# A change to a kernel

A Trainium2 kernel in raw Bass. Each change is traced through the code before it is run; then its result is given, and at the end why.

## The inputs

From the reference program:

~~~python
kernel_name = 'mk_macaron_d1_jaxref_r4_7463c1'
~~~

The reference program's inputs, by name, type and shape:

~~~text
L0_attn_x: float32 [4, 1024, 256]
L0_attn_Wq: float32 [256, 256]
L0_attn_bq: float32 [256]
L0_attn_Wk: float32 [256, 256]
L0_attn_bk: float32 [256]
L0_attn_Wv: float32 [256, 256]
L0_attn_bv: float32 [256]
L0_attn_Wo: float32 [256, 256]
L0_attn_bo: float32 [256]
L0_attn_J_attn: float32 [16, 16, 16]
L0_attn_lambda_attn: float32 []
L0_ffn_Wg: float32 [256, 8]
L0_ffn_W_in: float32 [8, 256, 1024]
L0_ffn_W_out: float32 [8, 512, 256]
~~~

## The kernel

This version passes the check below. Parts that the changes do not touch are left out, as marked.

~~~python
from contextlib import ExitStack
import concourse.bass as bass
from concourse import mybir
F32 = mybir.dt.float32
F32R = mybir.dt.float32r
BF16 = mybir.dt.bfloat16
I32 = mybir.dt.int32
ALU = mybir.AluOpType
ACT = mybir.ActivationFunctionType
AX = mybir.AxisListType
P = 128
BATCH, SEQ, D = 4, 1024, 256
TOK = BATCH * SEQ
NT = TOK // P
KD = D // P
EXP, TOPK, FF = 8, 2, 512
CAP = 1280
ST = CAP // P
KF = FF // P
ROW = D + 1
NOWHERE = 1 << 20
LN_EPS = 1e-5
CHUNKS = [(0, 512), (512, 512), (1024, 256)]
class Kit:
    def __init__(self, nc, ctx):
        self.nc, self.ctx = nc, ctx
        self.kept = {}
        self.steps, self.step_sems = {}, {}
    def step_sem(self, name):
        if name not in self.step_sems:
            self.step_sems[name] = self.sem(name)
        return self.step_sems[name]
    def part(self, eng):
        eng.sem_inc(self.step_sem("parted"), 1)
    def sb(self, name, shape, dt=F32, ctx=None):
        return (ctx or self.ctx).enter_context(self.nc.sbuf_tensor(name, shape, dt))
    def ps(self, name, shape, ctx=None, dt=F32):
        return (ctx or self.ctx).enter_context(self.nc.psum_tensor(f"{name}_psum", shape, dt))
    def sems_again(self, prefix, names):
        if prefix not in self.kept:
            self.kept[prefix] = self.sems(prefix, names)
        else:
            with self.nc.Block() as block:
                @block.sync
                def _(sp):
                    for sem in self.kept[prefix]:
                        sp.sem_clear(sem)
        return self.kept[prefix]
    def sem(self, name):
        return self.ctx.enter_context(self.nc.semaphore(name))
    def sems(self, prefix, names):
        return [self.sem(f"{prefix}_{n}") for n in names.split()]
def chain(kit, eng, sem):
    def link(ins):
        kit.steps[sem] = kit.steps.get(sem, 0) + 1
        ins.then_inc(kit.step_sem(sem), 1)
        eng.wait_ge(kit.step_sem(sem), kit.steps[sem])
    return link
def loop_chain(kit, eng, sem, i, steps):
    start = kit.steps.get(sem, 0)
    def link(ins):
        link.done += 1
        ins.then_inc(kit.step_sem(sem), 1)
        eng.wait_ge(kit.step_sem(sem), i * steps + (start + link.done))
    link.done = 0
    return link
def loop_done(kit, sem, link, trips, steps):
    assert link.done == steps
    kit.steps[sem] = kit.steps.get(sem, 0) + trips * steps
def constants(kit):
    nc = kit.nc
# ... lines 72 to 82 left out
    }
    return c
MASKED = -1e38
HEADS, HD = 16, 16
GH = 4
NG = HEADS // GH
HP = 32
PACK = 6 * HD
KT = SEQ // P
QC = 512
def empty_slots(eng, c, disp, e, sem):
    eng.dma_start(disp.rearrange("(q j) c -> q (j c)", j=ST)[bass.ds(e * P, P), :], c["blank"][:]).then_inc(sem, 16)
def tile_stats(nc, c, t):
    return nc.vector.bn_stats(c["stats"][:].rearrange("p t s -> p (t s)")[:, bass.ds(t * 6, 6)], c["x"][:, bass.ds(t * D, D)])
def build_constants(kit, c, x_dram, wg_dram, disp):
    nc = kit.nc
    stats_done, wg_in, blank_ready = kit.sems("const", "stats_done wg_in blank_ready")
    c["emptied"] = kit.sem("emptied")
    x_in = kit.sems("const_x_in", "0 1 2 3")
    rank_i = c["rank_i"]
    with nc.Block() as block:
        @block.sync
        def _(sp):
            xv = x_dram.rearrange("(t p) d -> p t d", p=P)
            for q in range(4):
                n = NT // 4
                sp.dma_start(c["x"][:, q * n * D:(q + 1) * n * D].rearrange("p (t d) -> p t d", d=D),
                             xv[:, q * n:(q + 1) * n, :]).then_inc(x_in[q], 16)
            sp.dma_start(c["wg"][:], wg_dram.rearrange("(k p) e -> p k e", p=P)).then_inc(wg_in, 16)
            sp.wait_ge(blank_ready, 2)
            for e in range(EXP):
                empty_slots(nc.sync, c, disp, e, c["emptied"])
            sp.wait_ge(wg_in, 16)
        @block.vector
        def _(dve):
            for q in range(4):
                dve.wait_ge(x_in[q], 16)
                with nc.vector.Fori(0, NT // 4 // 4) as i:
                    for u in range(4):
                        tile_stats(nc, c, i * 4 + (q * NT // 4 + u)).then_inc(stats_done, 1)
            dve.wait_ge(stats_done, NT)
        @block.gpsimd
        def _(pool):
            link = chain(kit, pool, "pool_step")
            nc.gpsimd.memset(c["blank"][:], 0.0).then_inc(blank_ready, 1)
            pool.wait_ge(blank_ready, 1)
            nc.gpsimd.memset(c["blank"][:].rearrange("p (j c) -> p j c", c=ROW)[:, :, D].bitcast(I32),
                             NOWHERE).then_inc(blank_ready, 1)
            for name, v in (("ident", 0.0), ("ident_bf", 0.0), ("before_bf", 1.0), ("ones_bf", 1.0),
                            ("mask", 0.0)):
                link(nc.gpsimd.memset(c[name][:], v))
            for name in ("ident", "ident_bf"):
                link(nc.gpsimd.affine_select(out=c[name][:], in_=c[name][:], compare_op=ALU.not_equal, fill=1.0,
                                             base=0, pattern=[[-1, P]], channel_multiplier=1))
            link(nc.gpsimd.affine_select(out=c["before_bf"][:], in_=c["before_bf"][:], compare_op=ALU.is_ge, fill=0.0,
                                         base=-1, pattern=[[1, P]], channel_multiplier=-1))
            link(nc.gpsimd.affine_select(out=c["mask"][:, QC - P:], in_=c["mask"][:, QC - P:], compare_op=ALU.is_ge,
                                         fill=MASKED, base=0, pattern=[[-1, P]], channel_multiplier=1))
            link(nc.gpsimd.iota(rank_i[:], pattern=[[-1, EXP]], base=EXP, channel_multiplier=0))
            link(nc.gpsimd.tensor_copy(c["rank"][:], rank_i[:]))
# ... lines 143 to 158 left out
NIN, NOUT = KD * 2 * FF, KF * D
W_PARTS = [(z * NIN // 2, (z + 1) * NIN // 2) for z in range(2)] + [(NIN, NIN + NOUT)]
def expert_weights(kit, ctx, r):
    sb = lambda n, dt=F32: kit.sb(f"e{r}_{n}", [P, NIN + NOUT], dt, ctx)
    return {"raw": sb("w_raw"), "hi": [sb(f"w_hi{u}", F32R) for u in range(2)], "lo": [sb(f"w_lo{u}", F32R) for u in range(2)]}
def load_weights(eng, weights, w_in_dram, w_out_dram, e, sem):
    eng.dma_start(weights["raw"][:, 0:NIN].rearrange("p (k f) -> p k f", k=KD),
                  w_in_dram.rearrange("e (k p) f -> p (e k) f", p=P)[:, bass.ds(e * KD, KD), :]).then_inc(sem, 16)
    eng.dma_start(weights["raw"][:, NIN:].rearrange("p (k d) -> p k d", k=KF),
                  w_out_dram.rearrange("e (k p) d -> p (e k) d", p=P)[:, bass.ds(e * KF, KF), :]).then_inc(sem, 16)
def route(kit, c, r, w_in_dram, w_out_dram, disp, ydram, gates, weights):
    nc, x, wg = kit.nc, c["x"], c["wg"]
    U = 8
    NCH, R = NT // U, 4
    with ExitStack() as ctx:
# ... lines 174 to 201 left out
        with nc.Block() as block:
            @block.sync
            def _(sp):
                load_weights(nc.sync, weights, w_in_dram, w_out_dram, 0, w_loaded)
                if r == 0:
                    zero = c["blank"][:].rearrange("p (j c) -> p j c", c=ROW)[:, 0:8, 0:D]
                    for q in range(TOPK * NT // 8):
                        sp.dma_start(ydram[q * 8 * P:(q + 1) * 8 * P, :].rearrange("(p j) c -> p j c", p=P),
                                     zero).then_inc(zeroed, 16)
                    sp.wait_ge(zeroed, 16 * (TOPK * NT // 8))
            @block.gpsimd
            def _(pool):
                link = chain(kit, pool, "pool_step")
                for k in range(TOPK):
                    link(nc.gpsimd.iota(rows4[:, :, k, D].bitcast(I32), pattern=[[P, NT]], base=k * TOK, channel_multiplier=1))
                pool.wait_ge(c["emptied"], 16 * EXP * (r + 1))
                for ch in range(NCH):
                    pool.wait_ge(dest_ready, ch + 1)
                    pool.wait_ge(row_kept, U + (ch + 1) * U)
                    if ch:
                        pool.wait_ge(sent1, 16 * ch * U)
                    for k, sent in enumerate((sent0, sent1)):
                        for u in range(U):
                            at = (ch * TOPK + k) * U + u
                            nc.gpsimd.indirect_dma_start(
                                disp, bass.IndirectOffsetOnAxis(ap=dest_i[:, at:at + 1], axis=0),
                                rows4[:, ch * U + u, k, :], None, bounds_check=EXP * CAP - 1, oob_is_err=False).then_inc(sent, 16)
                for sent in (sent0, sent1):
                    pool.wait_ge(sent, 16 * NT)
            @block.vector
            def _(dve):
# ... lines 233 to 289 left out
                STEPS = 33
# ... lines 291 to 313 left out
            def _(act):
                act.wait_ge(root_ready, 1)
                nc.scalar.activation(rstd[:], tmp[2][:], ACT.Sqrt).then_inc(root_done, 1)
                act.sem_inc(logits_done, R)
                with nc.scalar.Fori(0, NCH) as i:
                    for u in range(U):
                        t = i * U + u
                        act.wait_ge(tposed, t + 1 + U)
                        act.wait_ge(logits_done, t + 1)
                        nc.scalar.copy(xnT[u % R][:].rearrange("p k q -> p (k q)"), tp[u % R][:, 0:D]).then_inc(xnT_ready, 1)
                        nc.scalar.copy(rows[:, bass.ds(t * (TOPK * ROW), TOPK * ROW)].rearrange("p (k c) -> p k c", k=TOPK)[:, :, 0:D],
                                       stage[u][:].unsqueeze(1).to_broadcast([P, TOPK, D])).then_inc(row_kept, 1)
                    act.wait_ge(centred, i + 2)
                    nc.scalar.activation(prob[:], prob[:], ACT.Exp).then_inc(powered, 1)
                act.wait_ge(w_loaded, 32)
                nc.scalar.copy(weights["hi"][0][:], weights["raw"][:]).then_inc(w_split, 1)
            @block.tensor
            def _(pe):
                pe.sem_inc(xnT_ready, R)
                pe.sem_inc(centred, 1)
                def transposes(t, u):
                    pe.wait_ge(normed, t + 1)
                    pe.wait_ge(xnT_ready, t + 1)
                    for k in range(KD):
                        last = nc.tensor.transpose(tp[u % R][:, k * P:(k + 1) * P], stage[u][:, k * P:(k + 1) * P], c["ident"][:])
                    last.then_inc(tposed, 1)
                def project(t, u):
                    pe.wait_ge(xnT_ready, t + R + 1)
                    for k in range(KD):
                        last = nc.tensor.matmul(lg[:, u, :], xnT[u % R][:, k, :], wg[:, k, :], start=(k == 0), stop=(k == KD - 1))
                    last.then_inc(logits_done, 1)
                with nc.tensor.Fori(0, NCH) as i:
# ... lines 346 to 348 left out
                    for u in range(U):
                        if u + 2 < U:
                            transposes(i * U + u + 2, u + 2)
                        project(i * U + u, u)
                    pe.wait_ge(hot_ready, i + 1)
                    nc.tensor.matmul(within, c["before_bf"][:], hot_bf[:], start=True, stop=False)
# ... lines 355 to 361 left out
def experts(kit, c, r, w_in_dram, w_out_dram, disp, next_disp, ydram, spare, weights):
    nc = kit.nc
    with ExitStack() as ctx:
# ... lines 365 to 384 left out
        NC, NW = len(CHUNKS), len(W_PARTS)
# ... lines 386 to 388 left out
        RB = len(res)
        sent_in = lambda q, n: len([m for m in range(n) if m % RB == q])
        BODY = 2 * ST
        SENT = sent_in(0, BODY) * 16
        assert all(sent_in(q, BODY) * 16 == SENT for q in range(RB))
        m_ = lambda u, ci, f: (u * NC + ci) * KF + f
        def in_turn(eng, body):
            with eng.Fori(0, EXP // 2 - 1) as i:
                body(i, 0, True)
                body(i, 1, True)
            body(EXP // 2 - 1, 0, True)
            body(EXP // 2 - 1, 1, False)
        with nc.Block() as block:
            @block.sync
            def _(sp):
                sp.sem_inc(w_rest, NW)
                disp_v = disp.rearrange("(q j) c -> q (j c)", j=ST)
                def load_slots(e, u):
                    sp.dma_start(slots[u][:], disp_v[bass.ds(e * P, P), :]).then_inc(slots_in[u], 16)
                def load_next(e, u, first=False):
                    sp.wait_ge(w_rest, e * NW)
                    load_weights(nc.sync, weights, w_in_dram, w_out_dram, e, w_loaded)
                    if not first:
                        sp.wait_ge(slots_free, e)
                    load_slots(e, u)
                load_slots(0, 0)
                def empty_next(e):
                    if next_disp is not None:
                        empty_slots(nc.sync, c, next_disp, e, c["emptied"])
                load_next(1, 1, first=True)
                with nc.sync.Fori(0, EXP // 2 - 1) as i:
                    load_next(i * 2 + 2, 0)
                    empty_next(i * 2)
                    load_next(i * 2 + 3, 1)
                    empty_next(i * 2 + 1)
                for e in range(EXP - 2, EXP):
                    empty_next(e)
# ... lines 426 to 566 left out
                def transposes(e, u, tile, ci):
                    c0, n = CHUNKS[ci]
                    if ci == 0:
                        pe.wait_ge(slots_in[u], (tile + 1) * 16)
                    pe.wait_ge(s_lo_done, e * NC + ci + 1)
                    for j in range(n // P):
                        for k in range(KD):
                            at = (c0 // P + j) * ROW + k * P
                            last = nc.tensor.transpose(tp[:, k, j * P:(j + 1) * P], slots[u][:, at:at + P], c["ident"][:])
                    last.then_inc(s_tposed, 1)
# ... lines 577 to 624 left out
def combine(kit, c, r, ydram, gates, out_dram, proj=None):
    nc, x = kit.nc, c["x"]
    U, NB = 4, 4
    with ExitStack() as ctx:
# ... lines 629 to 632 left out
        with nc.Block() as block:
            @block.sync
            def _(sp):
                yv = ydram.rearrange("(k t p) d -> p k t d", k=TOPK, p=P)
                def load(s, u):
                    for k in range(TOPK):
                        sp.dma_start(y[u][:, k, :, :], yv[:, k, bass.ds(s * U, U), :]).then_inc(y_in[u], 16)
                def store(s):
                    if out_dram is not None:
                        sp.dma_start(out_dram.rearrange("(t p) d -> p t d", p=P)[:, bass.ds(s * U, U), :],
                                     x[:].rearrange("p (t d) -> p t d", d=D)[:, bass.ds(s * U, U), :]).then_inc(stored, 16)
                for u in range(NB):
                    load(u, u)
                if proj is not None:
                    load_projections(sp, proj)
                with nc.sync.Fori(0, NT // U // NB - 1) as i:
                    for u in range(NB):
                        s = i * NB + u
                        sp.wait_ge(mixed, (s + 1) * U)
                        load(s + NB, u)
                        store(s)
                for s in range(NT // U - NB, NT // U):
                    sp.wait_ge(mixed, (s + 1) * U)
                    store(s)
                if out_dram is not None:
                    sp.wait_ge(stored, NT // U * 16)
            @block.gpsimd
            def _(pool):
                if proj is not None:
                    nc.gpsimd.memset(proj["raw"][:, PROJ_W:], 0.0).then_inc(proj["j_zero"], 1)
                with nc.gpsimd.Fori(0, NT // U // NB) as i:
                    for u in range(NB):
                        s = i * NB + u
                        pool.wait_ge(scaled, (s + 1) * U)
                        kit.part(pool)
                        xs = x[:, bass.ds(s * (U * D), U * D)]
                        nc.gpsimd.tensor_tensor(xs, xs, y[u][:, 0, :, :].rearrange("p t d -> p (t d)"), ALU.add).then_inc(first, 1)
            @block.vector
            def _(dve):
                with nc.vector.Fori(0, NT // U // NB) as i:
                    for u in range(NB):
                        s = i * NB + u
                        dve.wait_ge(y_in[u], (i + 1) * 16 * TOPK)
                        dve.wait_ge(first, s + 1)
                        for v in range(U):
                            t = s * U + v
                            xt = x[:, bass.ds(t * D, D)]
                            nc.vector.scalar_tensor_tensor(xt, y[u][:, 1, v, :], gate(1, t), xt, ALU.mult, ALU.add).then_inc(mixed, 1)
                        if out_dram is None:
                            dve.wait_ge(mixed, (s + 1) * U)
                            for v in range(U):
                                tile_stats(nc, c, s * U + v).then_inc(stats_done, 1)
                if out_dram is None:
                    dve.wait_ge(stats_done, NT)
                if proj is not None:
                    dve.wait_ge(proj["split"], 1)
                    nc.vector.tensor_tensor(proj["lo"][:], proj["raw"][:], proj["hi"][:].bitcast(F32), ALU.subtract).then_inc(proj["split"], 1)
                    nc.vector.tensor_scalar(proj["bias"][:, 2, :], proj["bias"][:, 0, :], 0.25, None, ALU.mult).then_inc(proj["split"], 1)
            @block.scalar
            def _(act):
                with nc.scalar.Fori(0, NT // U // NB) as i:
                    for u in range(NB):
                        s = i * NB + u
                        act.wait_ge(y_in[u], (i + 1) * 16 * TOPK)
                        for v in range(U):
                            nc.scalar.activation(y[u][:, 0, v, :], y[u][:, 0, v, :], ACT.Copy, scale=gate(0, s * U + v)).then_inc(scaled, 1)
                if proj is not None:
                    act.wait_ge(proj["in"], proj["loads"] * 16)
                    nc.scalar.copy(proj["hi"][:], proj["raw"][:]).then_inc(proj["split"], 1)
PROJ_W = 3 * KD * D
def projections(kit, ctx, w):
    sb = lambda n, s, dt=F32: kit.sb(f"q_{n}", s, dt, ctx)
    proj = {"w": w, "raw": sb("w_raw", [P, PROJ_W + KD * P]), "loads": 3 + 2 * KD + 2 + HEADS,
            "hi": sb("w_hi", [P, PROJ_W + KD * P], F32R), "lo": sb("w_lo", [P, PROJ_W + KD * P], F32R),
            "bias": sb("bias", [P, 3, KD]),
            "bv": sb("bv", [P, D]), "lam": sb("lam", [P, 1])}
    proj["in"], proj["split"], proj["j_zero"] = kit.sems("q", "w_in w_split j_zero")
    return proj
def load_projections(eng, proj):
    w, loaded = proj["w"], proj["in"]
    for m, name in enumerate(("WqT", "WkT", "WvT")):
        eng.dma_start(proj["raw"][:, m * KD * D:(m + 1) * KD * D].rearrange("p (k e) -> p k e", k=KD),
                      w[name].rearrange("(k p) e -> p k e", p=P)).then_inc(loaded, 16)
    for m, name in enumerate(("bq", "bk")):
        for k in range(KD):
            eng.dma_start(proj["bias"][:, m, k:k + 1], w[name][k * P:(k + 1) * P].rearrange("(p o) -> p o", o=1)).then_inc(loaded, 16)
    eng.dma_start(proj["bv"][:], w["bv"].partition_broadcast(P)).then_inc(loaded, 16)
    eng.dma_start(proj["lam"][:], w["lam"].partition_broadcast(P)).then_inc(loaded, 16)
    eng.wait_ge(proj["j_zero"], 1)
    for h in range(HEADS):
        r0 = h * HD % P
        eng.dma_start(proj["raw"][r0:r0 + HD, PROJ_W + h * HD:PROJ_W + (h + 1) * HD], w["J"][h]).then_inc(loaded, 16)
def load_group(eng, group, packs, v_dram, gi, sem):
    qp, kp, vg = group
    for block_row, (qa, ka) in enumerate(((0, 4), (0, 5), (1, 4), (2, 6), (2, 7), (3, 6))):
        for t, a in ((qp, qa), (kp, ka)):
            eng.dma_start(t[block_row * HD:(block_row + 1) * HD, :, :].bitcast(F32),
                          packs[a].rearrange("b (g j r) c -> (b g) r j c", g=NG, j=GH)[bass.ds(gi, 1), :, :, :]
                          .rearrange("o r j c -> (o r) j c")).then_inc(sem, 16)
    eng.dma_start(vg[:].rearrange("p t h c -> p t (h c)"),
                  v_dram[bass.ds(gi, 1), :, :, :].rearrange("o t p c -> p (o t) c")).then_inc(sem, 16)
GROUP_LOADS = 13
def group_tiles(kit, ctx, u):
    return (kit.sb(f"a_qp{u}", [PACK + 1, GH, SEQ], F32R, ctx), kit.sb(f"a_kp{u}", [PACK + 1, GH, SEQ], F32R, ctx),
            kit.sb(f"a_vg{u}", [P, KT, GH, HP], F32, ctx))
def project(kit, c, proj, packs, v_dram, group, group_in):
    nc, x = kit.nc, c["x"]
    U = QC // P
    with ExitStack() as ctx:
        sb = lambda n, s, dt=F32: kit.sb(f"q_{n}", s, dt, ctx)
        ps = lambda n, s: kit.ps(f"q_{n}", s, ctx)
        mean, rstd = sb("mean", [P, NT]), sb("rstd", [P, NT])
        tmp = [sb(f"tmp{i}", [P, NT]) for i in range(3)]
        w_hi, w_lo, bias, bv, lam = (proj[n] for n in ("hi", "lo", "bias", "bv", "lam"))
        stage = [sb(f"stage{u}", [P, D]) for u in range(U)]
        x_hi, x_lo = ([sb(f"{n}{u}", [P, KD, QC], F32R) for u in range(2)] for n in ("x_hi", "x_lo"))
        full = {n: [sb(f"{n}{u}", [P, QC]) for u in range(KD)] for n in ("q", "tq", "t", "k", "tk")}
        tq_hi, tq_lo = ([sb(f"{n}{u}", [P, QC], F32R) for u in range(KD)] for n in ("tq_hi", "tq_lo"))
        pack = [sb(f"pack{u}", [P, 8, QC], F32R) for u in range(KD)]
        vals = sb("vals", [P, U, HEADS, HP])
        tp = ps("tp", [P, KD, QC])
        y_ps = [ps(f"y{u}", [P, QC]) for u in range(2)]
        t_ps = [ps(f"t{u}", [P, QC]) for u in range(KD)]
        v_ps = [ps(f"v{u}", [P, QC]) for u in range(2)]
        (v_ready, root_ready, root_done, normed, tposed, x_hi_done, x_lo_done,
         y_done, full_done, hi_done, lo_done, tq_rest, t_done, t_read, v_done, v_read, v_out, pool_lo) = kit.sems(
            "q", "v_ready root_ready root_done normed tposed x_hi_done x_lo_done "
            "y_done full_done hi_done lo_done tq_rest t_done t_read v_done v_read v_out pool_lo")
        pack_out = kit.sems("q_pack_out", "0 1")
        wt = lambda a, m, k, e0, n: a[:, (m * KD + k) * D + e0:(m * KD + k) * D + e0 + n]
        jt = lambda a, g: a[:, PROJ_W + g * P:PROJ_W + (g + 1) * P]
        Q_HI, Q_LO, T_HI, T_LO, K_HI, K_LO, TK_HI, TK_LO = range(8)
        def in_turn(eng, body):
            with eng.Fori(0, BATCH - 1) as b:
                body(b, True)
            body(BATCH - 1, False)
        with nc.Block() as block:
            @block.sync
            def _(sp):
                for sem, n in ((pool_lo, 6), (tq_rest, 2), (lo_done, 2), (t_read, 2), (full_done, 8), (v_out, 16), (pack_out[0], 16),
                               (pack_out[1], 16)):
                    sp.sem_inc(sem, n)
                def body(b, more):
                    for half in range(2):
                        i = b * 2 + half
                        for g in range(KD):
                            sp.wait_ge(pool_lo, 6 + (i + 1) * 6 - (3 if g == 0 else 0))
                            kit.part(sp)
                            sp.wait_ge(lo_done, 2 + (i + 1) * 2 - (1 if g == 0 else 0))
                            sp.dma_start(packs.rearrange("a b (g p) c -> b g p a c", p=P)[bass.ds(b, 1), g, :, :, half * QC:(half + 1) * QC]
                                         .rearrange("o p a c -> (o p) a c"),
                                         pack[g][:].bitcast(F32)).then_inc(pack_out[g], 16)
                        sp.wait_ge(v_read, (i + 1) * U + 2)
                        for g in range(NG):
                            sp.dma_start(v_dram.rearrange("(b g) t p c -> b g t p c", g=NG)
                                         [bass.ds(b, 1), g, half * U:(half + 1) * U, :, :].rearrange("o t p c -> p (o t) c"),
                                         vals[:, :, g * GH:(g + 1) * GH, :].rearrange("p u h c -> p u (h c)")).then_inc(v_out, 16)
                with nc.sync.Fori(0, BATCH - 1) as b:
                    body(b, True)
                for g in range(KD):
                    sp.wait_ge(pack_out[g], 16 + 2 * (BATCH - 1) * 16)
                sp.wait_ge(v_out, 16 + 2 * (BATCH - 1) * NG * 16)
                load_group(nc.sync, group, packs, v_dram, 0, group_in)
                body(BATCH - 1, False)
                for g in range(KD):
                    sp.wait_ge(pack_out[g], 16 + 2 * BATCH * 16)
                sp.wait_ge(v_out, 16 + 2 * BATCH * NG * 16)
            @block.gpsimd
            def _(pool):
                nc.gpsimd.memset(vals[:], 0.0).then_inc(v_ready, 1)
                pool.wait_ge(v_ready, 1)
                nc.gpsimd.memset(vals[:, :, :, HD:HD + 1], 1.0).then_inc(v_ready, 1)
                with nc.gpsimd.Fori(0, 2 * BATCH) as i:
                    for g in range(KD):
                        for n, (name, hi, lo) in enumerate((("q", Q_HI, Q_LO), ("k", K_HI, K_LO), ("tk", TK_HI, TK_LO))):
                            pool.wait_ge(hi_done, i * 10 + g * 5 + (1, 3, 4)[n])
                            nc.gpsimd.tensor_tensor(pack[g][:, lo, :], full[name][g][:], pack[g][:, hi, :].bitcast(F32),
                                                    ALU.subtract).then_inc(pool_lo, 1)
            @block.vector
            def _(dve):
                link = chain(kit, dve, "dve_step")
                rstd_of(nc, link, mean[:], rstd[:], c["stats"], [a[:] for a in tmp], root_ready, root_done)
                dve.wait_ge(v_ready, 2)
                dve.sem_inc(tposed, 1)
                def norm(i):
                    dve.wait_ge(tposed, i + 1)
                    for u in range(U):
                        t = i * U + u
                        nc.vector.tensor_scalar(stage[u][:], x[:, bass.ds(t * D, D)],
                                                mean[:, bass.ds(t, 1)], rstd[:, bass.ds(t, 1)],
                                                ALU.subtract, ALU.mult).then_inc(normed, 1)
                def x_rest(i, half):
                    dve.wait_ge(x_hi_done, i + 1)
                    nc.vector.tensor_tensor(x_lo[half][:], tp[:], x_hi[half][:].bitcast(F32), ALU.subtract).then_inc(x_lo_done, 1)
                def splits(i, g):
                    dve.wait_ge(pack_out[g], 16 + i * 16)
                    for n, (name, to) in enumerate((("q", pack[g][:, Q_HI, :]), ("tq", tq_hi[g][:]),
                                                    ("k", pack[g][:, K_HI, :]), ("tk", pack[g][:, TK_HI, :]))):
                        dve.wait_ge(full_done, 8 + i * 8 + g * 4 + n + 1)
                        nc.vector.tensor_copy(to, full[name][g][:]).then_inc(hi_done, 1)
                        if name == "tq":
                            dve.wait_ge(hi_done, i * 10 + g * 5 + 2)
                            nc.vector.tensor_tensor(tq_lo[g][:], full["tq"][g][:], tq_hi[g][:].bitcast(F32),
                                                    ALU.subtract).then_inc(tq_rest, 1)
                def tangents(i, g):
                    dve.wait_ge(t_done, i * 2 + g + 1)
                    dve.wait_ge(lo_done, i * 2 + 2)
                    nc.vector.tensor_scalar(full["t"][g][:], t_ps[g][:], lam[:, 0:1], None, ALU.mult).then_inc(t_read, 1)
                    dve.wait_ge(t_read, i * 2 + g + 1 + 2)
                    nc.vector.tensor_copy(pack[g][:, T_HI, :], full["t"][g][:]).then_inc(hi_done, 1)
                    dve.wait_ge(hi_done, i * 10 + g * 5 + 5)
                    nc.vector.tensor_tensor(pack[g][:, T_LO, :], full["t"][g][:], pack[g][:, T_HI, :].bitcast(F32),
                                            ALU.subtract).then_inc(lo_done, 1)
                def body(b, more):
                    for half in range(2):
                        i = b * 2 + half
                        go_on = more or half == 0
                        splits(i, 0)
                        tangents(i, 0)
                        if go_on:
                            norm(i + 1)
                        splits(i, 1)
                        tangents(i, 1)
                        if go_on:
                            x_rest(i + 1, 1 - half)
                        dve.wait_ge(v_out, 16 + i * NG * 16)
                        for u in range(U):
                            dve.wait_ge(v_done, i * U + u + 1)
                            nc.vector.tensor_tensor(vals[:, u, :, 0:HD], v_ps[u % 2][:, 0:D].rearrange("p (h c) -> p h c", c=HD),
                                                    bv[:].rearrange("p (h c) -> p h c", c=HD), ALU.add).then_inc(v_read, 1)
                norm(0)
                x_rest(0, 0)
                in_turn(nc.vector, body)
            @block.scalar
            def _(act):
                act.wait_ge(root_ready, 1)
                nc.scalar.activation(rstd[:], tmp[2][:], ACT.Sqrt).then_inc(root_done, 1)
                def x_high(i, half):
                    act.wait_ge(tposed, i + 2)
                    nc.scalar.copy(x_hi[half][:], tp[:]).then_inc(x_hi_done, 1)
                def body(b, more):
                    for half in range(2):
                        i = b * 2 + half
                        for g in range(KD):
                            for m in range(2):
                                n = g * 2 + m
                                names = (("q", "tq"), ("k", "tk"))[m]
                                act.wait_ge(y_done, i * 4 + n + 1)
                                act.wait_ge(pool_lo, i * 6 + 6)
                                act.wait_ge(tq_rest, i * 2 + 2)
                                if m == 0:
                                    nc.scalar.activation(full["q"][g][:], y_ps[n % 2][:], ACT.Identity, bias=bias[:, 2, g:g + 1],
                                                         scale=0.25).then_inc(full_done, 1)
                                else:
                                    nc.scalar.activation(full["k"][g][:], y_ps[n % 2][:], ACT.Identity,
                                                         bias=bias[:, 1, g:g + 1]).then_inc(full_done, 1)
                                nc.scalar.activation(full[names[1]][g][:], y_ps[n % 2][:], ACT.Tanh,
                                                     bias=bias[:, m, g:g + 1]).then_inc(full_done, 1)
                        if more or half == 0:
                            x_high(i + 1, 1 - half)
                x_high(0, 0)
                in_turn(nc.scalar, body)
            @block.tensor
            def _(pe):
                pe.wait_ge(proj["split"], 3)
                pe.sem_inc(x_lo_done, 1)
                pe.sem_inc(v_read, 2)
                def split_product(out, terms, last_sem):
                    for z, (a, b) in enumerate(terms):
                        last = nc.tensor.matmul(out, a, b, start=(z == 0), stop=(z == len(terms) - 1))
                    last.then_inc(last_sem, 1)
                def transposes(i):
                    pe.wait_ge(x_lo_done, i + 1)
                    for u in range(U):
                        pe.wait_ge(normed, i * U + u + 1)
                        for k in range(KD):
                            last = nc.tensor.transpose(tp[:, k, u * P:(u + 1) * P], stage[u][:, k * P:(k + 1) * P], c["ident"][:])
                    last.then_inc(tposed, 1)
                def q_or_k(i, half, g, m):
                    n = g * 2 + m
                    if n >= 2:
                        pe.wait_ge(full_done, 8 + i * 8 + (n - 1) * 2)
                    else:
                        pe.wait_ge(full_done, 8 + i * 8)
                    split_product(y_ps[n % 2][:], [(wt(a, m, k, g * P, P), b[half][:, k, :]) for k in range(KD)
                                                   for a, b in ((w_hi, x_hi), (w_hi, x_lo), (w_lo, x_hi))], y_done)
                def tangents(i, g):
                    pe.wait_ge(tq_rest, 2 + i * 2 + g + 1)
                    pe.wait_ge(t_read, i * 2 + 2)
                    split_product(t_ps[g][:], [(jt(w_hi, g), tq_hi[g][:]), (jt(w_hi, g), tq_lo[g][:]),
                                               (jt(w_lo, g), tq_hi[g][:])], t_done)
                def values(i, half, u):
                    pe.wait_ge(v_read, i * U + u + 1)
                    split_product(v_ps[u % 2][:, 0:D], [(a[half][:, k, u * P:(u + 1) * P], wt(b, 2, k, 0, D)) for k in range(KD)
                                                        for a, b in ((x_hi, w_hi), (x_lo, w_hi), (x_hi, w_lo))], v_done)
                def body(b, more):
                    for half in range(2):
                        i = b * 2 + half
                        pe.wait_ge(x_lo_done, i + 2)
                        q_or_k(i, half, 0, 0)
                        q_or_k(i, half, 0, 1)
                        q_or_k(i, half, 1, 0)
                        tangents(i, 0)
                        q_or_k(i, half, 1, 1)
                        if more or half == 0:
                            transposes(i + 1)
                        tangents(i, 1)
                        for u in range(U):
                            values(i, half, u)
                transposes(0)
                in_turn(nc.tensor, body)
def attend(kit, c, packs, v_dram, o_dram, bo_dram, group, group_in):
    nc, x = kit.nc, c["x"]
    GROUPS = BATCH * NG
    NB = 3
    def diagonal(k0):
        return [(k0, 0, 0, QC, 0), (k0 + 3, 7 * P, 3 * P, P, P), (k0 + 1, 4 * P, P, 3 * P, 0)], [(k0 + 2, 0, 2 * P, 2 * P, 0)]
    A0, B0 = diagonal(0)
    A1, B1 = diagonal(4)
    full_pair = lambda k0: [(k0, 0, 0, QC, 0), (k0 + 1, QC, 0, QC, 0)]
    STEPS = [(0, A0), (0, B0), (1, full_pair(0)), (1, full_pair(2)), (1, A1), (1, B1)]
    WIDTH = [1024, 256, 1024, 1024, 1024, 256]
    NS = len(STEPS)
    UNITS = [(3, 0), (0, 0), (4, 0), (1, 0), (5, 0), (2, 0), (6, 0), (4, 1), (7, 0), (5, 1), (7, 1), (6, 1)]
    NU = len(UNITS)
    with ExitStack() as ctx:
        sb = lambda n, s, dt=F32: kit.sb(f"a_{n}", s, dt, ctx)
        ps = lambda n, s: kit.ps(f"a_{n}", s, ctx)
        tiles = [group] + [group_tiles(kit, ctx, u) for u in range(1, NB)]
        qp, kp, vg = zip(*tiles)
        wts = [sb(f"wts{u}", [P, GH, 2 * QC]) for u in range(2)]
        parts = [sb(f"parts{u}", [P, KT, 2]) for u in range(2)]
        tops = [sb(f"tops{u}", [P, KT]) for u in range(2)]
        neg = [sb(f"neg{u}", [KT, P], F32R) for u in range(2)]
        o_sb = [sb(f"o_sb{u}", [P, QC]) for u in range(2)]
        masked = [sb(f"masked{u}", [P, QC], BF16) for u in range(3)]
        bo = sb("bo", [P, D])
        s_ps = [ps(f"s{u}", [P, 2 * QC]) for u in range(2)]
        NM = 3
        m_ps = [ps(f"m{u}", [P, QC]) for u in range(NM)]
        o_ps = ps("o", [P, QC])
        (made, bo_in, scored, weighed, cleared, mixed, maxed, max_read, topped, turned, negated, o_taken,
         bo_added) = kit.sems(
            "a", "made bo_in scored weighed cleared mixed maxed max_read topped turned negated o_taken bo_added")
        loaded = [group_in] + kit.sems("a_loaded", "1 2")
        row_in = kit.sems("a_row_in", "0 1 2 3")
        stored = kit.sems("a_stored", "0 1")
        NL = GROUP_LOADS
        MIX0, OUT0 = 2, 16
        on_diagonal = lambda s: [b for b in STEPS[s][1] if b[0] // 4 == STEPS[s][0]]
        clears = [sum(len(on_diagonal(z)) for z in range(s)) for s in range(NS + 1)]
        TURNS = (8, 15, 20)
        UNITS_AT = lambda q: [(q // 6, 2 * (q % 6) + d) for d in range(2)]
        FIRST = [(h, z) for h in range(GH) for z in (*range(NU), None)]
        ORDER = [e for q in range(NS * GH) for e in UNITS_AT(q) + ([(TURNS.index(q), None)] if q in TURNS else [])]
        ORDER.append((GH - 1, None))
        assert len(ORDER) % NM == 1 and FIRST[-NM:] == ORDER[-NM:]
        def bank(ub, order, entry):
            return (ub + order.index(entry)) % NM
        def before(n, order, entry):
            at = order.index(entry) - NM
            return (n, order[at]) if at >= 0 else (n - 1, ORDER[at])
        def groups(eng, body):
            assert GROUPS % NB == 1
            with eng.Fori(0, GROUPS // NB) as i:
                for u in range(NB):
                    body(i, u, False)
            body(GROUPS // NB, 0, True)
        with nc.Block() as block:
            @block.sync
            def _(sp):
                sp.dma_start(bo[:], bo_dram.partition_broadcast(P)).then_inc(bo_in, 16)
                def rows(gi, u):
                    for h in range(GH):
                        sp.wait_ge(negated, gi * GH + h + 1)
                        sp.dma_start(qp[u][PACK:PACK + 1, h, :].bitcast(F32), neg[h % 2][:].bitcast(F32)).then_inc(row_in[h], 16)
                def store(g):
                    for ch in range(2):
                        sp.wait_ge(o_taken, 1 + g * 2 + ch + 1)
                        sp.dma_start(o_dram.rearrange("g p c -> (g p) c")[bass.ds(g * P, P), ch * QC:(ch + 1) * QC],
                                     o_sb[ch][:]).then_inc(stored[ch], 16)
                def next_groups(g, u, more):
                    rows(g + 1, (u + 1) % NB)
                    if more:
                        sp.wait_ge(mixed, MIX0 + (g + 1) * NS)
                        load_group(nc.sync, tiles[u], packs, v_dram, g + NB, loaded[u])
                    store(g)
                for g in range(1, NB):
                    load_group(nc.sync, tiles[g], packs, v_dram, g, loaded[g])
                for ch in range(2):
                    sp.sem_inc(stored[ch], OUT0)
                rows(0, 0)
                FULL = (GROUPS - NB) // NB
                with nc.sync.Fori(0, FULL) as i:
                    for u in range(NB):
                        next_groups(i * NB + u, u, True)
                for g in range(FULL * NB, GROUPS - 1):
                    next_groups(g, g % NB, g + NB < GROUPS)
                store(GROUPS - 1)
                for ch in range(2):
                    sp.wait_ge(stored[ch], OUT0 + GROUPS * 16)
            @block.gpsimd
            def _(pool):
                link = chain(kit, pool, "pool_step")
                for u in range(2):
                    link(nc.gpsimd.memset(parts[u][:], -3e38))
                pool.sem_inc(made, 1)
                for u in range(NB):
                    link(nc.gpsimd.memset(kp[u][PACK:PACK + 1, :, :].bitcast(F32), 1.0))
                pool.sem_inc(made, 1)
                pool.wait_ge(bo_in, 16)
                xv = x[:].rearrange("p (t d) -> p t d", d=D)
                nc.gpsimd.tensor_tensor(xv, xv, bo[:].unsqueeze(1).to_broadcast([P, NT, D]), ALU.add).then_inc(bo_added, 1)
                def body(i, u, last):
                    g = i * NB + u
                    for s in range(NS):
                        for z, (kt, col, q0, w, lead) in enumerate(on_diagonal(s)):
                            if z == 0:
                                pool.wait_ge(weighed, 2 + g * NS * GH + (s + 1) * GH)
                                kit.part(pool)
                            block_w = wts[(u * NS + s) % 2][:, :, col:col + P]
                            nc.gpsimd.affine_select(out=block_w, in_=block_w, compare_op=ALU.is_ge, fill=0.0, base=0,
                                                    pattern=[[0, GH], [1, P]], channel_multiplier=-1).then_inc(cleared, 1)
                groups(nc.gpsimd, body)
            @block.vector
            def _(dve):
                dve.wait_ge(made, 1)
                dve.sem_inc(turned, 2)
                def maxima(n, ub, order, units):
                    for h, z in units:
                        qt, part = UNITS[z]
                        m = n * GH * NU + h * NU + z
                        dve.wait_ge(maxed, m + 1)
                        width = (qt + 1) * P - part * QC if part or qt < 4 else QC
                        top, seen = parts[h % 2][:, qt, part:part + 1], m_ps[bank(ub, order, (h, z))][:, 0:width]
                        if (qt + 1) * P == part * QC + width:
                            kit.part(dve)
                            nc.vector.tensor_tensor_reduce(masked[bank(ub, order, (h, z))][:, 0:width], seen, c["mask"][:, QC - width:], 1.0, MASKED,
                                                           ALU.add, ALU.max, top).then_inc(max_read, 1)
                        else:
                            nc.vector.reduce_max(top, seen, AX.X).then_inc(max_read, 1)
                        if z == NU - 1:
                            dve.wait_ge(max_read, m + 1)
                            dve.wait_ge(turned, n * GH + h + 1)
                            nc.vector.reduce_max(tops[h % 2][:], parts[h % 2][:], AX.X).then_inc(topped, 1)
                            dve.wait_ge(topped, n * GH + h + 1)
                def body(i, u, last):
                    g = i * NB + u
                    for s in range(NS):
                        for j in range(GH):
                            q = s * GH + j
                            if not last:
                                maxima(g + 1, (u + 1) % NB, ORDER, UNITS_AT(q))
                maxima(0, 0, FIRST, [e for e in FIRST if e[1] is not None])
                groups(nc.vector, body)
            @block.scalar
            def _(act):
                act.sem_inc(mixed, 2)
                def negate(n, ub, order, h):
                    act.wait_ge(turned, n * GH + h + 1 + 2)
# ... lines 1093 to 1101 left out
                def body(i, u, last):
                    g = i * NB + u
                    for s in range(NS):
                        for j in range(GH):
                            q = s * GH + j
                            act.wait_ge(scored, g * NS * GH + q + 1)
                            if j == 0:
                                act.wait_ge(mixed, g * NS + s + 1)
                            w = WIDTH[s]
                            nc.scalar.activation(wts[(u * NS + s) % 2][:, j, 0:w], s_ps[q % 2][:, 0:w], ACT.Exp).then_inc(weighed, 1)
                            if s == 2 and j == 3:
                                take(g, 0)
                            if not last and q in TURNS:
                                negate(g + 1, (u + 1) % NB, ORDER, TURNS.index(q))
                    take(g, 1)
                    if not last:
                        negate(g + 1, (u + 1) % NB, ORDER, GH - 1)
# ... lines 1119 to 1122 left out
            def _(pe):
                pe.sem_inc(weighed, 2)
                pe.sem_inc(o_taken, 1)
                def free_bank(n, order, entry, first):
                    if first and order.index(entry) < NM:
                        return
                    n, (h, z) = before(n, order, entry)
                    if z is None:
# ... lines 1131 to 1169 left out
                def body(i, u, last):
                    g = i * NB + u
                    if not last:
                        pe.wait_ge(loaded[(u + 1) % NB], (i + (u + 1) // NB + 1) * NL * 16)
                    for s in range(NS):
                        for j in range(GH):
                            q = s * GH + j
                            units = [] if last else UNITS_AT(q)
                            for h, z in units[:1]:
                                max_unit(g + 1, (u + 1) % NB, ORDER, h, z)
                            score(g, u, s, j)
                            for h, z in units[1:]:
                                max_unit(g + 1, (u + 1) % NB, ORDER, h, z)
                            if s and j > 1:
                                blocks = STEPS[s - 1][1]
                                part = ([], blocks[:1], blocks[1:])[j - 1] if len(blocks) > 1 else (blocks if j == 2 else [])
                                if part:
                                    mix(g, u, s - 1, part, part[-1] is blocks[-1])
                            if not last and q in TURNS:
                                turn(g + 1, (u + 1) % NB, ORDER, TURNS.index(q))
                    mix(g, u, NS - 1, STEPS[NS - 1][1], True)
                    if not last:
                        turn(g + 1, (u + 1) % NB, ORDER, GH - 1)
# ... lines 1193 to 1199 left out
def project_out(kit, c, o_dram, inv_dram, wo_dram):
    nc, x = kit.nc, c["x"]
    U = QC // P
    with ExitStack() as ctx:
# ... lines 1204 to 1206 left out
        NY = U
# ... lines 1208 to 1211 left out
        NL = KD * 2
        assert BATCH * HEADS * SEQ == P * QC
        with nc.Block() as block:
            @block.sync
            def _(sp):
                of_heads = o_dram.rearrange("g (j r) (a c) -> (g j) r a c", j=GH, a=2)
                sp.dma_start(sums[:], of_heads[:, HD, :, :]).then_inc(sums_in, 16)
                sp.dma_start(wo[:], wo_dram.rearrange("(k p) d -> p k d", p=P)).then_inc(wo_in, 16)
                sp.wait_ge(inverted, 1)
                sp.dma_start(inv_dram, sums[:]).then_inc(inv_out, 16)
                sp.wait_ge(inv_out, 16)
                sp.sem_inc(averaged, 2)
                inv_of = inv_dram.rearrange("(h a) c -> h a c", a=2)
                HK = P // HD
                with nc.sync.Fori(0, BATCH) as b:
                    for half in range(2):
                        sp.wait_ge(averaged, b * 2 + half + 1)
                        for k in range(KD):
                            heads = bass.ds(b * HEADS + k * HK, HK)
                            sp.dma_start(o[half][:, k, :], of_heads[heads, 0:HD, half, :]).then_inc(o_in[half], 16)
                            sp.dma_start(inv[half][:, k, :], inv_of[heads, half:half + 1, :]
                                         .to_broadcast([HK, HD, QC])).then_inc(o_in[half], 16)
            @block.vector
            def _(dve):
                dve.wait_ge(sums_in, 16)
                nc.vector.reciprocal(sums[:], sums[:]).then_inc(inverted, 1)
                with nc.vector.Fori(0, BATCH) as b:
                    def add(half):
                        for u in range(U):
                            t = (b * 2 + half) * U + u
                            dve.wait_ge(y_done, 2 * U + t + 1)
                            xt = x[:, bass.ds(t * D, D)]
                            nc.vector.tensor_tensor(xt, y_ps[u % NY][:, 0:D], xt, ALU.add).then_inc(y_read, 1)
                        for u in range(U):
                            t = (b * 2 + half) * U + u
                            dve.wait_ge(y_read, NY + t + 1)
                            tile_stats(nc, c, t).then_inc(stats_done, 1)
                    add(0)
                    add(1)
                dve.wait_ge(stats_done, NT)
            @block.gpsimd
            def _(pool):
                pool.sem_inc(y_done, 2 * U)
                with nc.gpsimd.Fori(0, BATCH) as b:
                    for half in range(2):
                        pool.wait_ge(o_in[half], (b + 1) * NL * 16)
                        kit.part(pool)
                        pool.wait_ge(y_done, (b * 2 + half + 1) * U)
                        nc.gpsimd.tensor_tensor(mean[half][:], o[half][:], inv[half][:], ALU.mult).then_inc(averaged, 1)
            @block.tensor
            def _(pe):
                pe.wait_ge(wo_in, 16)
                pe.sem_inc(y_read, NY)
                with nc.tensor.Fori(0, BATCH) as b:
                    for half in range(2):
                        i = b * 2 + half
                        pe.wait_ge(averaged, i + 1 + 2)
                        for u in range(U):
                            t = i * U + u
                            pe.wait_ge(y_read, t + 1)
                            for k in range(KD):
                                last = nc.tensor.matmul(y_ps[u % NY][:, 0:D], mean[half][:, k, u * P:(u + 1) * P], wo[:, k, :],
                                                        start=(k == 0), stop=(k == KD - 1))
                            last.then_inc(y_done, 1)
def program(nc, x, w, out):
    with ExitStack() as ctx:
        kit = Kit(nc, ctx)
        c = constants(kit)
        gates = kit.sb("gates", [P, TOPK, NT])
        scratch = lambda name, shape: nc.dram_tensor(name, shape, F32, kind="Internal").ap()
        disp = [scratch(f"disp{r}", (EXP * CAP, ROW)) for r in range(2)]
        ydram = scratch("choice_rows", (TOPK * TOK, D))
        spare = scratch("spare", (4, P, 16))
        packs = scratch("packs", (8, BATCH, D, SEQ))
        v_dram = scratch("values", (BATCH * NG, KT, P, GH * HP))
        o_dram = scratch("attended", (BATCH * NG, P, SEQ))
        inv_dram = scratch("inverse_sums", (P, QC))
        def mixture(r):
            with ExitStack() as both:
                weights = expert_weights(kit, both, r)
                route(kit, c, r, w["W_in"], w["W_out"], disp[r], ydram, gates, weights)
                experts(kit, c, r, w["W_in"], w["W_out"], disp[r], None if r else disp[1], ydram, spare, weights)
        with ExitStack() as first:
            c["blank"] = kit.sb("blank", [P, ST * ROW], F32, first)
            build_constants(kit, c, x, w["Wg"], disp[0])
            mixture(0)
        with ExitStack() as attention:
            group = group_tiles(kit, attention, 0)
            group_in = kit.sem("a_loaded_0")
            with ExitStack() as projecting:
                proj = projections(kit, projecting, w)
                combine(kit, c, 0, ydram, gates, None, proj)
                project(kit, c, proj, packs, v_dram, group, group_in)
            attend(kit, c, packs, v_dram, o_dram, w["bo"], group, group_in)
        project_out(kit, c, o_dram, inv_dram, w["WoT"])
        mixture(1)
        combine(kit, c, 1, ydram, gates, out)
_NAMES = ["Wg", "W_in", "W_out", "WqT", "WkT", "WvT", "WoT", "bq", "bk", "bv", "bo", "J", "lam"]
def kernel(**inputs):
    import numpy as np
    import concourse.bacc as bacc
    from concourse.bass_utils import run_bass_kernel_spmd
    a = lambda n: np.asarray(inputs[n])
    arrays = {"x": a("L0_attn_x").reshape(TOK, D), "Wg": a("L0_ffn_Wg"), "W_in": a("L0_ffn_W_in"), "W_out": a("L0_ffn_W_out"),
              "J": a("L0_attn_J_attn"), "lam": a("L0_attn_lambda_attn").reshape(1)}
    for n in ("q", "k", "v", "o"):
        arrays[f"W{n}T"] = a(f"L0_attn_W{n}").T
        arrays[f"b{n}"] = a(f"L0_attn_b{n}")
    arrays = {n: np.ascontiguousarray(v) for n, v in arrays.items()}
    nc = bacc.Bacc("TRN2", target_bir_lowering=False, num_devices=1)
    dram = {n: nc.dram_tensor(f"in_{n}", v.shape, mybir.dt.from_np(v.dtype), kind="ExternalInput").ap() for n, v in arrays.items()}
    out = nc.dram_tensor("out", (TOK, D), F32, kind="ExternalOutput").ap()
    program(nc, dram["x"], {n: dram[n] for n in _NAMES}, out)
    got = run_bass_kernel_spmd(nc, [{f"in_{n}": v for n, v in arrays.items()}], core_ids=[0])
    return got.results[0]["out"].reshape(BATCH, SEQ, D)
~~~

## The check

Each version is built for the chip and then run in the instruction-level simulator with its race detector on. The run must end, and the outputs must be finite and agree with the reference within bounds. A version can fail by a data race, a semaphore race, a deadlock, NaN or inf, wrong values, a read of memory that it has not written, or a refusal by the build. The simulator fills memory that was never written with NaN and refuses most reads of bytes that still belong to an earlier tile.

## Change 1, to the kernel above

~~~diff
--- before.py
+++ after.py
@@ -794,9 +794,6 @@
                 sp.wait_ge(v_out, 16 + 2 * (BATCH - 1) * NG * 16)
                 load_group(nc.sync, group, packs, v_dram, 0, group_in)
                 body(BATCH - 1, False)
-                for g in range(KD):
-                    sp.wait_ge(pack_out[g], 16 + 2 * BATCH * 16)
-                sp.wait_ge(v_out, 16 + 2 * BATCH * NG * 16)
             @block.gpsimd
             def _(pool):
                 nc.gpsimd.memset(vals[:], 0.0).then_inc(v_ready, 1)
@@ -941,7 +938,8 @@
                             values(i, half, u)
                 transposes(0)
                 in_turn(nc.tensor, body)
-def attend(kit, c, packs, v_dram, o_dram, bo_dram, group, group_in):
+    return [(sem, 16 + 2 * BATCH * 16) for sem in pack_out] + [(v_out, 16 + 2 * BATCH * NG * 16)]
+def attend(kit, c, packs, v_dram, packs_out, o_dram, bo_dram, group, group_in):
     nc, x = kit.nc, c["x"]
     GROUPS = BATCH * NG
     NB = 3
@@ -1017,6 +1015,8 @@
                         sp.wait_ge(mixed, MIX0 + (g + 1) * NS)
                         load_group(nc.sync, tiles[u], packs, v_dram, g + NB, loaded[u])
                     store(g)
+                for sem, count in packs_out:
+                    sp.wait_ge(sem, count)
                 for g in range(1, NB):
                     load_group(nc.sync, tiles[g], packs, v_dram, g, loaded[g])
                 for ch in range(2):
@@ -1301,8 +1301,8 @@
             with ExitStack() as projecting:
                 proj = projections(kit, projecting, w)
                 combine(kit, c, 0, ydram, gates, None, proj)
-                project(kit, c, proj, packs, v_dram, group, group_in)
-            attend(kit, c, packs, v_dram, o_dram, w["bo"], group, group_in)
+                packs_out = project(kit, c, proj, packs, v_dram, group, group_in)
+            attend(kit, c, packs, v_dram, packs_out, o_dram, w["bo"], group, group_in)
         project_out(kit, c, o_dram, inv_dram, w["WoT"])
         mixture(1)
         combine(kit, c, 1, ydram, gates, out)
~~~

### Trace

1. The hunks in order:
   - Hunk 1 deletes the last waits of `project`'s sync stream: `pack_out[g]` at `16 + 2 * BATCH * 16` and `v_out` at `16 + 2 * BATCH * NG * 16`. The buffers concerned are `pack[0..1]` and `vals` in SBUF, and `packs` and `v_dram` in DRAM.
   - Hunk 2 makes `project` return those (semaphore, count) pairs and gives `attend` a `packs_out` parameter.
   - Hunk 3 places the waits in `attend`'s sync stream, after the `bo` load and before the loads of groups 1 and 2.
   - Hunk 4 passes the list through `program`.

2. Counts. `pack_out[g]` is seeded with 16 and gains 16 on each of 2*4 = 8 halves, ending at 144; the wait asks 16+128 = 144. `v_out` is seeded with 16 and gains 4*16 on each of 8 halves, ending at 528; the wait asks 528. Both are reachable, so there is no deadlock.

3. Do the semaphores outlive `project`? `kit.sems` enters them on `self.ctx`, the program's stack, not `project`'s `ctx`. They stay allocated, and the returned list holds live objects. The names match in the caller and callee, so this closes.

4. DRAM side. Could groups 1 and 2 be loaded before their rows have landed? `load_group(nc.sync, tiles[g], ...)` for g=1,2 now follows the full-count waits on the same sequencer, and later loads follow too. Group 0 belongs to batch 0 and is loaded behind the surviving waits at `16 + 2 * (BATCH - 1) * 16`. The DRAM reads are ordered.

5. SBUF side. What are the moved waits' DMAs still reading? In the last half (i=7), `sp.dma_start(packs..., pack[g][:]...)` reads `pack`, and four `sp.dma_start(v_dram..., vals[:, :, g*GH:(g+1)*GH, :]...)` read `vals`. After hunk 1 the sync stream ends upon issuing them. `pack` and `vals` are entered on `project`'s own `ExitStack`, which closes on return, and `projecting` closes right after. Only `group` survives. Their addresses are then free for `attend`.

6. Layout in bytes per partition, counted from the end of `group`, under stack-like reuse and ignoring small padding.
   - `projections`: raw, hi and lo are 3*7168 = 21504; bias, bv and lam are 24+1024+4, so about 22560.
   - `project`: mean, rstd and tmp take 640, to 23200; stage 4096, to 27296; x_hi and x_lo 16384, to 43680; full 20480, to 64160; tq 8192, to 72352; pack 2*16384, to 105120; vals 8192, to 113312.
   - `attend`: groups 1 and 2 take 2*36864 = 73728; wts 2*16384, to 106496; parts 2*64, to 106624; tops 64, to 106688; neg 1024, to 107712; o_sb 4096, to 111808; masked 3072, to 114880; bo follows.

7. Thus `parts` at 106496..106624 lies inside the old `vals` at 105120..113312, with more than 1 KiB of margin on the low side. The offset of 1376 B is element 344: u=0, head 10, which the g=2 value DMA reads. `wts` overlaps `pack`.

8. Who writes `parts` first? Pool's first instruction in `attend` is `link(nc.gpsimd.memset(parts[u][:], -3e38))`, with no wait before it. `packs_out` is waited for only by sync. Could a block boundary order it? A meeting of the engines covers what they have run, and sync has merely issued the DMAs. The Trainium skill's DMA page says that data is known to have landed only at the full completion count, and that most of the roughly 2 µs fixed cost is completion. The printed code has no wait by Pool on `v_out` after the last value DMAs. The memset and the DMA reads of `vals` are unordered.

9. Could Pool's last work in `project` imply completion? It ends with `pool_lo` increments, which precede the last pack DMAs, and so cannot show them or the value DMAs finished. The suspicion stands.

10. Other places. `masked` also overlaps `vals`; DVE writes it after `maxed`, whose producing lines are left out. `wts` over `pack` is written after `scored`; part of that chain is left out too. The `kp[1]` and `kp[2]` memsets at 16384..32768 and 53248..69632 miss `pack` and `vals`. The `bo` load, issued before the new waits, lies at 114880, beyond `vals`.

11. Weighing: DRAM ordering and counts hold, and nothing blocks. The SBUF source lifetime does not hold: the memset of `parts` meets `vals` bytes under an unfinished DMA read at the very start of `attend`. Wrong stored values could follow, but the unordered pair is met first. The remaining doubt is the allocator's reuse of freed addresses. The forecast is a data race.

Verdict before the run: it fails with a data race (chance of passing: 5 in 100).

### Result

The version read memory that it had not written, or went out of bounds.

~~~text
RuntimeError: Attempt to read data for sbuf tensor q_vals (id: 118) accessed memory that's potentially conflicting with
  - a_masked0 (line 36, 
~~~

## Trying a fix

Steps 7 and 8 found it: the message's q_vals (id 118) is `vals`, still being read by DMA. Step 10 places a_masked0 there; step 6 gives 111808..112832 inside 105120..113312. The message is cut in "line 36", so other names may follow. Pool needs the counts.

~~~diff
--- before.py
+++ after.py
@@ -1035,4 +1035,6 @@
             def _(pool):
                 link = chain(kit, pool, "pool_step")
+                for sem, count in packs_out:
+                    pool.wait_ge(sem, count)
                 for u in range(2):
                     link(nc.gpsimd.memset(parts[u][:], -3e38))
~~~

Pool now writes `parts` only after counts 144, 144 and 528, and DVE's `made` wait carries that order to `masked` and `tops`. The writes of `neg` and `wts` likely follow through `turned`, `negated` and `row_in`. The DMAs are already issued, so nothing blocks. The remaining risk is `bo`, loaded before sync's waits, but its computed start 114880 clears `vals` by 1568 bytes. Chance of passing: 90 in 100.

The patched version passed the check.

The run confirms that holding Pool until the DMA counts are full cures the fault; the patched version was not run on a chip. It does not show which tensor was written first. The try's order for `neg` and `wts` guesses at left-out lines. Pool's `kp` memsets and `bo` addition, which write no byte of `pack` or `vals`, now wait as well, as do the first maxima behind `made`, so much of the overlap sought is given up.

## Why change 1 failed

The rule is read from the message and the check's text: the simulator refuses most reads of a tensor's bytes once another tensor has taken them. Before the change, `project`'s sync stream waited for the full counts before the scope closed. Allocation alone is not the fault, since the passing run allocates alike. A chip could be harmed too (not run): `memset(parts[u][:], -3e38)` can overwrite `vals` still being sent.

The trace in hindsight. Step 11 went wrong: "the unordered pair is met first. ... The forecast is a data race." Steps 5 to 9 had the cause, but the trace assumed that the race detector would report it. The check's own text says the simulator "refuses most reads of bytes that still belong to an earlier tile". A late read of a freed tensor whose bytes have gone to another is the mirror of that case, so the ownership check had to be weighed against the detector.

Step 10 had the pair in sight, "`masked` also overlaps `vals`", and set it aside as waiting on `maxed`. Counted in `vals`, `masked0` covers u=3, heads 4 to 12, so the g=1 DMA already reaches it, while `parts` first meets the g=2 DMA. Step 7's element 344 recounts correctly. Why the message lists `a_masked0` first is not settled by the passing run, in which the new Pool wait stands ahead of `parts` and, through `made`, of `masked`.

To carry over. When a completion wait is moved past the end of the scope that owns a DMA's SBUF source, check which new tensors take those bytes, see that each of their writers is ordered after the count, by its own wait or through another engine's, and allow for a late read of the freed tensor being refused as an ownership fault instead of reported as a race.
